# Attention stage: the softmax-sum tiles are shared out anew between GpSimd and Vector, and Vector's row-maximum and reciprocal sequences are spread over several steps

A Trainium2 kernel in raw Bass, reviewed for correctness before it was run.

## The reference

~~~python
import numpy as np
import jax
import jax.numpy as jnp
def _softmax(x, axis=-1):
    return jax.nn.softmax(x, axis=axis)
def _gelu(x):
    return jax.nn.gelu(x, approximate=True)
def _silu(x):
    return jax.nn.silu(x)
def _sigmoid(x):
    return jax.nn.sigmoid(x)
def _layernorm(x, axis=-1, eps=1e-05):
    m = jnp.mean(x, axis=axis, keepdims=True)
    v = jnp.var(x, axis=axis, keepdims=True)
    return (x - m) / jnp.sqrt(v + eps)
def _scatter_add(tgt, idx, src, axis=0):
    return tgt.at[idx].add(src)
def _segment_sum(src, seg, n):
    return jax.ops.segment_sum(src, seg, n)
kernel_name = 'mk_cond_seq_d1_seqx_r2_4a9d24'
def setup_inputs(seed: int=0):
    np.random.seed(seed)
    _w = jnp.asarray
    def _rec_inputs():
        import jax
        import jax.numpy as jnp
        _rk = jax.random.key(seed)
        x = 7.22e-05 + 1 * jax.random.normal(jax.random.fold_in(_rk, 1), (2, 2048, 512), jnp.float32)
        _lenS = 2048 - jax.random.randint(jax.random.fold_in(_rk, 7), (2,), 0, max(1, 2048 // 4) + 1, jnp.int32)
        _lenS2 = 2048 - jax.random.randint(jax.random.fold_in(_rk, 8), (2,), 0, max(1, 2048 // 4) + 1, jnp.int32)
        cond_1024 = 0.0061147 + 1.02565 * jax.random.normal(jax.random.fold_in(_rk, 11), (2, 512), jnp.float32)
        return (x, cond_1024)
    x, cond_1024 = _rec_inputs()
    def _L0_cond_setup():
        import jax, jax.numpy as jnp
        import numpy as np
        B, L, D, NH, MLP = (4, 1024, 512, 16, 2048)
        KD = D // NH
        EPS = 1e-05
        def layer_norm(x, scale=None):
            mu = jnp.mean(x, axis=-1, keepdims=True)
            var = jnp.var(x, axis=-1, keepdims=True)
            y = (x - mu) * jax.lax.rsqrt(var + EPS)
            return y * scale if scale is not None else y
        def rotary_pos_emb(x):
            dim, seq = (x.shape[-1], x.shape[-2])
            inv_freqs = 10000.0 ** (-jnp.arange(0, dim, 2, dtype=jnp.float32) / dim)
            grid = jnp.arange(seq, dtype=jnp.float32)[:, None] * inv_freqs[None, :]
            sin = jnp.repeat(jnp.sin(grid), 2, axis=-1)
            cos = jnp.repeat(jnp.cos(grid), 2, axis=-1)
            x1, x2 = (x[..., ::2], x[..., 1::2])
            xs = jnp.stack([-x2, x1], axis=-1).reshape(x.shape)
            return x * cos + xs * sin
        key = jax.random.key(seed)
        ks = jax.random.split(key, 11)
        def lin(k, fan_in, fan_out):
            return jax.random.normal(k, (fan_in, fan_out), jnp.float32) / np.sqrt(fan_in)
        return {'x': jax.random.normal(ks[0], (B, L, D), jnp.float32), 't_emb': jax.random.normal(ks[1], (B, 1, D), jnp.float32), 'w_scale': lin(ks[2], D, D), 'w_offset': lin(ks[3], D, D), 'wq': lin(ks[4], D, D), 'wk': lin(ks[5], D, D), 'wv': lin(ks[6], D, D), 'wo': lin(ks[7], D, D), 'mlp_ln_scale': jnp.ones((D,), jnp.float32), 'w1': lin(ks[8], D, MLP), 'w2': lin(ks[9], MLP, D)}
    _L0_cond_all = _L0_cond_setup()
    _L0_cond_in = {k: v for k, v in _L0_cond_all.items() if k in ('w_scale', 'w_offset', 'wq', 'wk', 'wv', 'wo', 'mlp_ln_scale', 'w1', 'w2')}
    del _L0_cond_all
    return {'x': x, 'cond_1024': cond_1024, 'L0_cond_w_scale': _L0_cond_in['w_scale'], 'L0_cond_w_offset': _L0_cond_in['w_offset'], 'L0_cond_wq': _L0_cond_in['wq'], 'L0_cond_wk': _L0_cond_in['wk'], 'L0_cond_wv': _L0_cond_in['wv'], 'L0_cond_wo': _L0_cond_in['wo'], 'L0_cond_mlp_ln_scale': _L0_cond_in['mlp_ln_scale'], 'L0_cond_w1': _L0_cond_in['w1'], 'L0_cond_w2': _L0_cond_in['w2']}
def reference(x, cond_1024, L0_cond_w_scale, L0_cond_w_offset, L0_cond_wq, L0_cond_wk, L0_cond_wv, L0_cond_wo, L0_cond_mlp_ln_scale, L0_cond_w1, L0_cond_w2):
    import jax
    import jax.numpy as jnp
    def _L0_cond_ref(x, t_emb, w_scale, w_offset, wq, wk, wv, wo, mlp_ln_scale, w1, w2):
        import jax, jax.numpy as jnp
        import numpy as np
        B, L, D, NH, MLP = (4, 1024, 512, 16, 2048)
        KD = D // NH
        EPS = 1e-05
        def layer_norm(x, scale=None):
            mu = jnp.mean(x, axis=-1, keepdims=True)
            var = jnp.var(x, axis=-1, keepdims=True)
            y = (x - mu) * jax.lax.rsqrt(var + EPS)
            return y * scale if scale is not None else y
        def rotary_pos_emb(x):
            dim, seq = (x.shape[-1], x.shape[-2])
            inv_freqs = 10000.0 ** (-jnp.arange(0, dim, 2, dtype=jnp.float32) / dim)
            grid = jnp.arange(seq, dtype=jnp.float32)[:, None] * inv_freqs[None, :]
            sin = jnp.repeat(jnp.sin(grid), 2, axis=-1)
            cos = jnp.repeat(jnp.cos(grid), 2, axis=-1)
            x1, x2 = (x[..., ::2], x[..., 1::2])
            xs = jnp.stack([-x2, x1], axis=-1).reshape(x.shape)
            return x * cos + xs * sin
        b, l, d = x.shape
        scale = t_emb @ w_scale
        offset = t_emb @ w_offset
        h = layer_norm(x) * scale + offset
        q = h @ wq / jnp.sqrt(jnp.asarray(d, h.dtype))
        q = q.reshape(b, l, NH, KD).transpose(0, 2, 1, 3)
        k = (h @ wk).reshape(b, l, NH, KD).transpose(0, 2, 1, 3)
        v = (h @ wv).reshape(b, l, NH, KD).transpose(0, 2, 1, 3)
        q = rotary_pos_emb(q)
        k = rotary_pos_emb(k)
        logits = jnp.einsum('bhik,bhjk->bhij', q, k)
        a = jax.nn.softmax(logits, axis=-1)
        y = jnp.einsum('bhij,bhjv->bhiv', a, v)
        y = y.transpose(0, 2, 1, 3).reshape(b, l, d)
        x = x + y @ wo
        h2 = layer_norm(x, mlp_ln_scale)
        h2 = jax.nn.gelu(h2 @ w1) @ w2
        return x + h2
    x = _L0_cond_ref(x, cond_1024[:, None, :], L0_cond_w_scale, L0_cond_w_offset, L0_cond_wq, L0_cond_wk, L0_cond_wv, L0_cond_wo, L0_cond_mlp_ln_scale, L0_cond_w1, L0_cond_w2)
    return x
_drawn_inputs = setup_inputs
def setup_inputs(seed=0):
    import zlib
    import numpy as np
    out = dict(_drawn_inputs(seed))
    spreads = {'L0_cond_mlp_ln_scale': (1.0, 0.2)}
    factors = {'L0_cond_w_scale': 2.711, 'L0_cond_wq': 4.07, 'L0_cond_wk': 4.092}
    for name, (base, spread) in spreads.items():
        noise = np.random.default_rng([zlib.crc32(name.encode()), seed]).standard_normal(out[name].shape)
        drawn = base * np.exp(spread * noise) if base else spread * noise
        out[name] = jnp.asarray(drawn.astype(out[name].dtype))
    for name, factor in factors.items():
        out[name] = (out[name] * factor).astype(out[name].dtype)
    return out
~~~

## The kernel before

This version passed the check below.

Parts that the change does not touch are left out, as marked.

~~~python
from contextlib import ExitStack
import numpy as np
import concourse.bass as bass
from concourse import mybir
F32 = mybir.dt.float32
F32R = mybir.dt.float32r
ALU = mybir.AluOpType
ACT = mybir.ActivationFunctionType
AX = mybir.AxisListType
P = 128
BATCH, SEQ, D, HEADS, MLP = 2, 2048, 512, 16, 2048
KD = D // HEADS
EPS = 1e-5
T = BATCH * SEQ
CH = 512
NCHUNK = T // CH
TT = CH // P
CT = D // P
FT = MLP // P
G = P // KD
JT = SEQ // P
IC = SEQ // CH
NATT = BATCH * CT * IC
HI, LO = 0, 1
# ... lines 25 to 30 left out
def qkv_stage(nc, x, cond, w_scale, w_offset, wq, wk, wv, cos, sin, ident, qk_d, v_d):
    ctx = ExitStack()
    with ctx:
        def sb(name, shape, dt=F32):
            return ctx.enter_context(nc.sbuf_tensor("a_" + name, shape, dt))
        def sem(name):
            return ctx.enter_context(nc.semaphore("a_" + name))
        XR = 2
        RR = 2
        SR = 4
        TILES = 2 * CT
        BANKS = TILES + TT
        PR = 4
# ... lines 44 to 65 left out
        proj = ctx.enter_context(nc.psum_tensor("a_proj", [P, PR, CH], F32))
        turned = ctx.enter_context(nc.psum_tensor("a_turned", [P, CT, CH], F32))
# ... lines 68 to 94 left out
        with nc.Block() as block:
# ... lines 96 to 135 left out
            def _(act):
# ... lines 137 to 149 left out
                def split_w(n):
                    act.wait_ge(w_in_loaded[n % 2], 16 * (n // 2 + 1))
                    for k in range(CT):
                        act.activation(w[:, n - 2, HI, k], w_in[:, n % 2, k], ACT.Copy).then_inc(w_hi, 1)
                norm_std(0)
                modulate(0, 0)
                for n in (2, 3, 4):
                    split_w(n)
                def chunk(c, par, i, last):
                    if not last:
                        norm_std(c + 1)
                    for m in range(TILES):
# ... lines 162 to 164 left out
                        act.activation(raw[:, m % RR], proj[:, m % PR], ACT.Copy,
                                       scale=float(D) ** -0.5 if m < CT else 1.0).then_inc(proj_out, 1)
                        if m:
                            high(c, m - 1)
                    high(c, TILES - 1)
                    if not last:
                        modulate(c + 1, (i + par) // 2)
                    for a in range(TT):
# ... lines 173 to 175 left out
                def high(c, m):
                    s = m % SR
                    act.wait_ge(rot_done, TILES * c + m + 1 + RR)
                    act.wait_ge(rot_stored[s], 16 * (TILES // SR * c + m // SR) + 16)
                    act.activation(rot_s[:, s, HI], rot[:, m % RR], ACT.Copy).then_inc(rot_hi, 1)
                chunks_in_pairs(act, NCHUNK // 2, chunk)
            @block.vector
            def _(dve):
# ... lines 184 to 188 left out
                def norm(c, par):
# ... lines 190 to 199 left out
                    for a in range(TT):
                        nc.vector.tensor_scalar(xn[:, a], x_in[:, par, a], mv[:, a, 0:1], rstd[:, a:a + 1],
                                                ALU.subtract, ALU.mult).then_inc(xn_done, 1)
                def split_h(c, par):
                    for k in range(CT):
                        dve.wait_ge(h_full_done, CT * c + k + 1)
                        nc.vector.tensor_copy(h[:, par, HI, k], h_full[:, k % 2]).then_inc(h_hi, 1)
                        dve.wait_ge(h_hi, CT * c + k + 1)
                        nc.vector.tensor_tensor(h[:, par, LO, k], h_full[:, k % 2], h[:, par, HI, k].bitcast(F32),
                                                ALU.subtract).then_inc(h_split, 1)
                norm(0, 0)
                split_h(0, 0)
                for n in (2, 3, 4):
                    for k in range(CT):
                        dve.wait_ge(w_hi, CT * (n - 2) + k + 1)
                        nc.vector.tensor_tensor(w[:, n - 2, LO, k], w_in[:, n % 2, k], w[:, n - 2, HI, k].bitcast(F32),
                                                ALU.subtract).then_inc(w_lo, 1)
                dve.wait_ge(consts_in, 64)
                def chunk(c, par, i, last):
                    if not last:
                        norm(c + 1, 1 - par)
                    at = (c % IC) * CH
                    for m in range(TILES):
# ... lines 223 to 233 left out
                        nc.vector.tensor_tensor(rot[:, s], swap[:, s], by_cos[:, s], ALU.add).then_inc(rot_done, 1)
                    if not last:
                        split_h(c + 1, 1 - par)
                chunks_in_pairs(dve, NCHUNK // 2, chunk)
            @block.gpsimd
            def _(pool):
# ... lines 240 to 242 left out
                def low(c, m):
                    pool.wait_ge(rot_hi, TILES * c + m + 1)
                    s = m % SR
                    nc.gpsimd.tensor_tensor(rot_s[:, s, LO], rot[:, m % RR], rot_s[:, s, HI].bitcast(F32),
                                            ALU.subtract).then_inc(rot_lo, 1)
                def chunk(c, par, i, last):
                    at = (c % IC) * CH
# ... lines 250 to 260 left out
            def _(pe):
# ... lines 262 to 270 left out
                def turn(c):
                    pe.wait_ge(xn_done, (TT + 1) * (c + 2))
                    for k in range(CT):
                        for a in range(TT):
                            mm = pe.transpose(turned[:, k, a * P:(a + 1) * P], xn[:, a, k * P:(k + 1) * P], id_t[:])
                        mm.then_inc(turned_done, 1)
                pe.wait_ge(mod_done, 1)
                turn(0)
                def chunk(c, par, i, last):
                    pe.wait_ge(h_split, CT * (c + 1) + 2)
                    for m in range(TILES):
                        wi = m // CT
                        pe.wait_ge(w_lo, CT * (wi + 1))
                        pe.wait_ge(proj_out, BANKS * c + m + 1)
                        cols = bass.ds((m % CT) * P, P)
                        for k in range(CT):
                            for n, (x1, x2) in enumerate(((HI, HI), (HI, LO), (LO, HI))):
                                mm = pe.matmul(proj[:, m % PR], w[:, wi, x1, k, cols], h[:, par, x2, k],
                                               start=k == 0 and n == 0, stop=k == CT - 1 and n == 2)
                        mm.then_inc(proj_done, 1)
                    if not last:
                        turn(c + 1)
                    pe.wait_ge(w_lo, 3 * CT)
                    for a in range(TT):
                        pe.wait_ge(proj_out, BANKS * c + TILES + a + 1)
                        rows = bass.ds(a * P, P)
                        for k in range(CT):
                            for n, (x1, x2) in enumerate(((HI, HI), (HI, LO), (LO, HI))):
                                mm = pe.matmul(proj[:, (TILES + a) % PR], h[:, par, x1, k, rows], w[:, 2, x2, k],
                                               start=k == 0 and n == 0, stop=k == CT - 1 and n == 2)
                        mm.then_inc(proj_done, 1)
                chunks_in_pairs(pe, NCHUNK // 2, chunk)
def attention_stage(nc, qk_d, v_d, ident, y_d):
    ctx = ExitStack()
    with ctx:
        def sb(name, shape, dt=F32):
            return ctx.enter_context(nc.sbuf_tensor("b_" + name, shape, dt))
        def sem(name):
            return ctx.enter_context(nc.semaphore("b_" + name))
        ROWS = 3 * KD
        UNITS = G * TT
        AHEAD = 4
        ER = 8
        TURN_AT = 13
        OUT_AT = 2
        POOL_TILES = (0, 1, 3, 5, 6, 8, 9, 10, 12, 13)
        DVE_TILES = (2, 4, 7, 11)
        PE_TILES = tuple(t for t in range(JT) if t not in POOL_TILES + DVE_TILES)
        POOL_ADDS = len(POOL_TILES) - 1
        DVE_ADDS = G * (len(DVE_TILES) - 1)
        BANKS = 3
        SLOTS = G * JT + 2
        WIDE_SLOTS = 2 * UNITS + 1
        HALF = SEQ // 2
        k_main = sb("k_main", [ROWS + 2, G, SEQ], F32R)
        k_max = sb("k_max", [ROWS, G, SEQ], F32R)
        q_max = sb("q_max", [ROWS, G, CH], F32R)
        q_main = sb("q_main", [ROWS + 2, 2, G, CH], F32R)
        v_t = sb("v_t", [P, JT, P])
        weight = sb("weight", [P, ER, G, CH])
        sum_pool = sb("sum_pool", [P, 2, G, CH])
        sum_dve = sb("sum_dve", [P, G, CH])
        ones = sb("ones", [P, KD])
        id_t = sb("id_t", [P, P])
        half_max = sb("half_max", [P, UNITS, 2])
        top = sb("top", [P, UNITS])
        top_s = sb("top_s", [P, 2, UNITS], F32R)
        top_row = sb("top_row", [UNITS, 2, P])
        y_raw = sb("y_raw", [P, CH])
        sum_turned = sb("sum_turned", [P, CH // KD, KD])
        inverse_c = sb("inverse_c", [P, CH // KD])
        inverse = sb("inverse", [P, CH])
        y_out = sb("y_out", [P, 2, CH])
        logits = ctx.enter_context(nc.psum_tensor("b_logits", [P, BANKS, CH], F32))
        wide = ctx.enter_context(nc.psum_tensor("b_wide", [P, 2, HALF], F32))
        y_ps = ctx.enter_context(nc.psum_tensor("b_y_ps", [P, CH], F32))
        id_in = sem("id_in")
        consts = sem("consts")
        q_main_in = [sem(f"q_main_in{i}") for i in range(2)]
        q_max_in = [sem(f"q_max_in{g}") for g in range(G)]
        k_max_in = [sem(f"k_max_in{g}") for g in range(G)]
        kv_in = [sem(f"kv_in{j}") for j in range(IC)]
        top_in = [sem(f"top_in{i}") for i in range(2)]
        main_done = sem("main_done")
        exp_done = sem("exp_done")
        wide_done = sem("wide_done")
        wide_read = sem("wide_read")
        top_done = sem("top_done")
        y_steps = sem("y_steps")
        pool_sum = sem("pool_sum")
        dve_sum = sem("dve_sum")
        y_copied = sem("y_copied")
# ... lines 363 to 365 left out
        def slot(n, s, g):
            last = isinstance(n, int) and n == NATT - 1
            return 2 + SLOTS * n + G * s + g + (2 if (s, g) >= (TURN_AT, 2) and not last else 0)
        def turn_slot(n, part):
            return 2 + SLOTS * n + G * TURN_AT + 2 + part
        def bank(n, s, g):
            return slot(n if isinstance(n, int) else 0, s, g) % BANKS
        def wide_slot(n, s, half):
            before = 2 * (UNITS + AHEAD) - 1 + WIDE_SLOTS * n
            with_sums = s > OUT_AT or (s == OUT_AT and half) or (isinstance(n, int) and n == 0)
            return before + 2 * s + half + (1 if with_sums else 0)
        def sums_slot(n):
            if isinstance(n, int) and n >= NATT - 2:
                return wide_slot(NATT - 2, UNITS - AHEAD - 1, 1) + 1 + n - (NATT - 2)
            return wide_slot(n + 1, OUT_AT, 1) - 1
        def pair_of(n, par, s, half):
            return wide_slot(n if isinstance(n, int) else 2 + par, s, half) % 2
        def sums_pair(n, par):
            return sums_slot((n if isinstance(n, int) else 2 + par) - 1) % 2
        def adds_of(tiles, t):
            return max(tiles.index(t), 1)
        def has_unit(s, left):
            return left > (1 if s + AHEAD >= UNITS else 0)
        def chunks(eng, chunk):
            chunk(0, 0, 0, NATT - 1)
            chunk(1, 1, 0, NATT - 2)
            with eng.Fori(1, NATT // 2 - 1) as i:
                chunk(2 * i, 0, i, NATT)
                chunk(2 * i + 1, 1, i, NATT)
            chunk(NATT - 2, 0, NATT // 2 - 1, 1)
            chunk(NATT - 1, 1, NATT // 2 - 1, 0)
        def stack(name, n):
            for r, part in enumerate((HI, HI, LO) if name == "q" else (HI, LO, HI)):
                src = qk_d[0 if name == "q" else 1][n][part]
                yield slice(r * KD, (r + 1) * KD), src.rearrange("(g d) t -> d g t", d=KD)
        with nc.Block() as block:
            @block.sync
            def _(sp):
# ... lines 404 to 409 left out
                def load_k_max(quad, g):
                    for r, part in enumerate((HI, LO, HI)):
                        src = qk_d[1][bass.ds(IC * quad, IC), part, g * KD:(g + 1) * KD, :].rearrange("j d t -> d j t")
                        sp.dma_start(k_max[r * KD:(r + 1) * KD, g].bitcast(F32).rearrange("d (j t) -> d j t", t=CH),
                                     src).then_inc(k_max_in[g], 16)
# ... lines 415 to 417 left out
                def load_kv(quad, j):
                    for rows, src in stack("k", IC * quad + j):
                        sp.dma_start(k_main[rows, :, j * CH:(j + 1) * CH].bitcast(F32), src).then_inc(kv_in[j], 16)
                    src = v_d[bass.ds((quad // CT) * JT + TT * j, TT), :, bass.ds((quad % CT) * P, P)]
                    sp.dma_start(v_t[:, TT * j:TT * (j + 1)], src.rearrange("j p d -> p j d")).then_inc(kv_in[j], 16)
                def load_top(par):
                    for part in (HI, LO):
                        row = q_main[ROWS + part:ROWS + part + 1, par].bitcast(F32)
                        sp.dma_start(row.rearrange("o g (i t) -> o (g i) t", t=P), top_row[:, part]).then_inc(top_in[par], 16)
                def store_y(quad, ic, par):
                    sp.dma_start(y_d[(quad // CT) * (IC * CT) + ic * CT + quad % CT], y_out[:, par]).then_inc(y_stored[par], 16)
# ... lines 429 to 438 left out
                load_top(0)
                def chunk(n, ic, left):
                    par = ic % 2
                    quad = n // IC
                    if left:
                        sp.wait_ge(main_done, 2 + SLOTS * n)
                        load_q_main(n + 1, 1 - par)
                    for g in range(G):
                        if left > 1:
                            last_unit = TT * (g + 1) - 1
                            sp.wait_ge(wide_done, wide_slot(n, last_unit - AHEAD, 1) + 1 if g else wide_slot(n, 0, 0))
                            load_q_max(n + 2, g)
                            if ic == IC - 2:
                                load_k_max(quad + 1, g)
                        if g == 1 and not (isinstance(n, int) and n == 0):
                            sp.wait_ge(y_done, n + 1)
                            store_y(quad if ic else quad - 1, (ic - 1) % IC, 1 - par)
                        if g and left and ic == IC - 1:
                            sp.wait_ge(y_steps, JT * n + TT * g + ER)
                            load_kv(quad + 1, g - 1)
                    if left:
                        sp.wait_ge(exp_done, turn_slot(n, 1) + 1 + BANKS)
                        load_top(1 - par)
                        if ic == IC - 1:
                            sp.wait_ge(y_steps, JT * (n + 1) + ER)
                            load_kv(quad + 1, IC - 1)
                for ic in range(IC):
                    chunk(ic, ic, NATT)
                with sp.Fori(1, NATT // IC - 1) as quad:
                    for ic in range(IC):
                        chunk(IC * quad + ic, ic, NATT)
                for ic in range(IC):
                    chunk(NATT - IC + ic, ic, IC - 1 - ic)
                sp.wait_ge(y_done, NATT + 1)
                store_y(NATT // IC - 1, IC - 1, 1)
                for s in y_stored:
                    sp.wait_ge(s, 16 * NATT // 2 + 16)
            @block.scalar
            def _(act):
                act.sem_inc(exp_done, BANKS)
                act.sem_inc(y_copied, 1)
                def turned(k, part, b):
                    act.wait_ge(main_done, k + 1)
                    act.activation(top_row[:, part], logits[0:UNITS, b, 0:P], ACT.Copy).then_inc(exp_done, 1)
                def copy_y(n):
                    act.wait_ge(y_steps, JT * (n + 1) + ER)
                    act.wait_ge(y_done, n + 1)
                    act.activation(y_raw[:], y_ps[:], ACT.Copy).then_inc(y_copied, 1)
                for part in (HI, LO):
                    turned(part, part, part)
                def chunk(n, par, i, left):
                    for s in range(JT):
                        act.wait_ge(y_steps, JT * n + s + 1)
                        old, when = (s - ER) % JT, n - (s < ER)
                        if old in POOL_TILES:
                            act.wait_ge(pool_sum, POOL_ADDS * when + adds_of(POOL_TILES, old) + POOL_ADDS)
                        if old in DVE_TILES:
                            act.wait_ge(dve_sum, DVE_ADDS * when + G * adds_of(DVE_TILES, old) + DVE_ADDS)
                        if old in PE_TILES and not (isinstance(when, int) and when < 0):
                            act.wait_ge(wide_read, sums_slot(when) + 3)
                        for g in range(G):
                            if g == 2 and s == 0 and not (isinstance(n, int) and n == 0):
                                copy_y(n - 1)
                            if g == 2 and s == TURN_AT and left:
                                for part in (HI, LO):
                                    turned(turn_slot(n, part), part, turn_slot(0, part) % BANKS)
                            act.wait_ge(main_done, slot(n, s, g) + 1)
                            act.activation(weight[:, s % ER, g], logits[:, bank(n, s, g)], ACT.Exp).then_inc(exp_done, 1)
                chunks(act, chunk)
                copy_y(NATT - 1)
            @block.vector
            def _(dve):
                dve.sem_inc(wide_read, 2)
                dve.sem_inc(dve_sum, DVE_ADDS)
                nc.vector.memset(ones[:], 1.0).then_inc(consts, 1)
                nc.vector.memset(k_main[ROWS:ROWS + 2].bitcast(F32), -1.0).then_inc(consts, 1)
                def maximum(k, pair, u, half):
                    dve.wait_ge(wide_done, k + 1)
                    nc.vector.reduce_max(half_max[:, u, half:half + 1], wide[:, pair], AX.X).then_inc(wide_read, 1)
                def add(n, k, g):
                    t = DVE_TILES[k]
                    dve.wait_ge(exp_done, slot(n, t, g) + 1 + BANKS)
                    if k > 1:
                        dve.wait_ge(dve_sum, DVE_ADDS * (n + 1) + G * (k - 2) + g + 1)
                    first = weight[:, DVE_TILES[0] % ER, g] if k == 1 else sum_dve[:, g]
                    nc.vector.tensor_tensor(sum_dve[:, g], first, weight[:, t % ER, g], ALU.add).then_inc(dve_sum, 1)
                def tops(n, k):
                    dve.wait_ge(wide_read, k + 3)
                    nc.vector.tensor_tensor(top[:], half_max[:, :, 0], half_max[:, :, 1], ALU.max).then_inc(top_done, 1)
                    dve.wait_ge(top_done, 3 * n + 1)
                    nc.vector.tensor_copy(top_s[:, HI], top[:]).then_inc(top_done, 1)
                    dve.wait_ge(top_done, 3 * n + 2)
                    nc.vector.tensor_tensor(top_s[:, LO], top[:], top_s[:, HI].bitcast(F32), ALU.subtract).then_inc(top_done, 1)
                def turn_sums(n, pair):
                    dve.wait_ge(wide_done, sums_slot(n) + 1)
                    nc.vector.transpose(sum_turned[:].rearrange("p b c -> p (b c)"), wide[:, pair, 0:CH]).then_inc(wide_read, 1)
                def invert_sums(n):
                    dve.wait_ge(wide_read, sums_slot(n) + 3)
                    dve.wait_ge(y_done, n + 1)
                    nc.vector.reciprocal(inverse_c[:], sum_turned[:, :, 0]).then_inc(inv_steps, 1)
                    dve.wait_ge(inv_steps, 2 * n + 1)
                    nc.vector.transpose(inverse[:].rearrange("p (b c) -> p b c", c=KD),
                                        inverse_c[:].unsqueeze(2).broadcast_to([P, CH // KD, KD])).then_inc(inv_steps, 1)
                for u in range(UNITS + AHEAD):
                    if u == UNITS:
                        tops(0, 2 * UNITS - 1)
                    for half in range(2):
                        maximum(2 * u + half, half, u % UNITS, half)
                def chunk(n, par, i, left):
                    adds = [(k, g) for k in range(1, len(DVE_TILES)) for g in range(G)]
                    for s in range(JT):
                        for half in range(2):
                            if has_unit(s, left):
                                maximum(wide_slot(n, s, half), pair_of(n, par, s, half), (s + AHEAD) % UNITS, half)
                            if adds and DVE_TILES[adds[0][0]] < s and (half == 0 or len(adds) >= JT - s):
                                add(n, *adds.pop(0))
                            if s == OUT_AT and half == 0 and not (isinstance(n, int) and n == 0):
                                turn_sums(n - 1, sums_pair(n, par))
                            if s == OUT_AT and half == 1 and not (isinstance(n, int) and n == 0):
                                invert_sums(n - 1)
                        if left and s + AHEAD == UNITS - 1:
                            tops(n + 1, wide_slot(n, s, 1))
                chunks(dve, chunk)
                turn_sums(NATT - 1, sums_slot(NATT - 1) % 2)
                invert_sums(NATT - 1)
            @block.gpsimd
            def _(pool):
                pool.sem_inc(pool_sum, POOL_ADDS)
                pool.sem_inc(y_done, 1)
                def finish(n, par, i):
                    pool.wait_ge(y_copied, n + 2)
                    pool.wait_ge(y_stored[par], 16 * i + 16)
                    pool.wait_ge(inv_steps, 2 * n + 2)
                    nc.gpsimd.tensor_tensor(y_out[:, par], y_raw[:], inverse[:], ALU.mult).then_inc(y_done, 1)
                def chunk(n, par, i, left):
                    for k, t in enumerate(POOL_TILES[1:], 1):
                        if k == 2 and not (isinstance(n, int) and n == 0):
                            finish(n - 1, 1 - par, i - 1 + par)
                        pool.wait_ge(exp_done, slot(n, t, G - 1) + 1 + BANKS)
                        if k == 1:
                            if not (isinstance(n, int) and n < 2):
                                pool.wait_ge(wide_read, sums_slot(n - 2) + 3)
                        else:
                            pool.wait_ge(pool_sum, POOL_ADDS * n + k - 1 + POOL_ADDS)
                        first = weight[:, POOL_TILES[0] % ER] if k == 1 else sum_pool[:, par]
                        nc.gpsimd.tensor_tensor(sum_pool[:, par], first, weight[:, t % ER], ALU.add).then_inc(pool_sum, 1)
                chunks(pool, chunk)
                finish(NATT - 1, 1, NATT // 2 - 1)
            @block.tensor
            def _(pe):
                pe.sem_inc(y_steps, ER)
                pe.wait_ge(consts, 2)
                pe.wait_ge(id_in, 16)
                def max_half(k, pair, n, u, half, parts=(0, 1)):
                    g, a = u // TT, u % TT
                    if a == 0 and half == parts[0] == 0:
                        pe.wait_ge(q_max_in[g], 48 * (n + 1))
                        pe.wait_ge(k_max_in[g], 48 * (n // IC + 1))
                    if parts[0] == 0:
                        pe.wait_ge(wide_read, k + 1)
                    for part in parts:
                        at = half * HALF + part * CH
                        mm = pe.matmul(wide[:, pair, part * CH:(part + 1) * CH], q_max[:, g, a * P:(a + 1) * P],
                                       k_max[:, g, at:at + CH], start=True, stop=True)
                    if parts[-1]:
                        mm.then_inc(wide_done, 1)
                def turn(k, n, part, b):
                    if part == 0:
                        pe.wait_ge(top_done, 3 * (n + 1))
                    pe.wait_ge(exp_done, k + 1)
                    pe.transpose(logits[0:UNITS, b, 0:P], top_s[:, part].bitcast(F32), id_t[:]).then_inc(main_done, 1)
                def main(n, par, s, g):
                    pe.wait_ge(exp_done, slot(n, s, g) + 1)
                    pe.matmul(logits[:, bank(n, s, g)], k_main[:, g, s * P:(s + 1) * P], q_main[:, par, g],
                              start=True, stop=True).then_inc(main_done, 1)
                def with_v(n, s):
# ... lines 615 to 617 left out
                    for g in range(G):
                        head = slice(g * KD, (g + 1) * KD)
                        mm = pe.matmul(y_ps[head], v_t[:, s, head], weight[:, s % ER, g], start=s == 0, stop=s == JT - 1)
                    mm.then_inc(y_steps, 1)
                def sums(n, par, pair):
                    pe.wait_ge(wide_read, sums_slot(n) + 1)
                    pe.wait_ge(dve_sum, DVE_ADDS * (n + 1) + DVE_ADDS)
                    pe.wait_ge(pool_sum, POOL_ADDS * (n + 1) + POOL_ADDS)
                    parts = [weight[:, t % ER] for t in PE_TILES] + [sum_dve, sum_pool[:, par]]
                    for k, part in enumerate(parts):
                        for g in range(G):
                            mm = pe.matmul(wide[g * KD:(g + 1) * KD, pair, 0:CH], ones[:], part[:, g],
                                           start=k == 0, stop=k == len(parts) - 1)
                    mm.then_inc(wide_done, 1)
                for u in range(UNITS + AHEAD):
                    if u == UNITS + 2:
                        for part in (HI, LO):
                            turn(part, 0, part, part)
                    for half in range(2):
                        max_half(2 * u + half, half, u // UNITS, u % UNITS, half)
                def chunk(n, par, i, left):
                    first = isinstance(n, int) and n == 0
                    def max_of_step(s, half, parts=(0, 1)):
                        if has_unit(s, left):
                            u = s + AHEAD
                            max_half(wide_slot(n, s, half), pair_of(n, par, s, half), n + 1 + u // UNITS, u % UNITS, half, parts)
                    pe.wait_ge(q_main_in[par], 48 * (i + 1))
                    pe.wait_ge(top_in[par], 32 * (i + 1))
                    for s in range(JT):
                        if s % TT == 0:
                            pe.wait_ge(kv_in[s // TT], 64 * (n // IC + 1))
# ... lines 649 to 652 left out
                        if s:
                            with_v(n, s - 1)
                        elif not first:
                            with_v(n - 1, JT - 1)
                        if s == OUT_AT and not first:
                            sums(n - 1, 1 - par, sums_pair(n, par))
                        if s == TURN_AT and left:
                            for part in (HI, LO):
                                turn(turn_slot(n, part), n + 1, part, turn_slot(0, part) % BANKS)
                        main(n, par, s, 2)
                        main(n, par, s, 3)
                        max_of_step(s, 1)
                chunks(pe, chunk)
                with_v(NATT - 1, JT - 1)
                sums(NATT - 1, 1, sums_slot(NATT - 1) % 2)
def mlp_stage(nc, x, y_d, wo, ln_scale, w1, w2, ident, out):
    ctx = ExitStack()
    with ctx:
        def sb(name, shape, dt=F32):
            return ctx.enter_context(nc.sbuf_tensor("c_" + name, shape, dt))
        def sem(name):
            return ctx.enter_context(nc.semaphore("c_" + name))
        SPLIT_AT = {2: 0, 4: 1, 6: 2, 8: 3}
        WO_AT = {4: 0, 6: 1, 8: 2, 10: 3}
        ADD_AT = {5: 0, 7: 1, 9: 2, 11: 3}
        NORM_AT = 12
        PIECES = CT + CT * CT + FT
        GROUP = CT + FT // CT
# ... lines 681 to 696 left out
        up_ps = ctx.enter_context(nc.psum_tensor("c_up_ps", [P, 2, CH], F32))
        aux_ps = ctx.enter_context(nc.psum_tensor("c_aux_ps", [P, 2, CH], F32))
        out_ps = ctx.enter_context(nc.psum_tensor("c_out_ps", [P, TT, D], F32))
# ... lines 700 to 726 left out
        y_v = y_d.rearrange("(c q) p t -> c p q t", q=CT)
        pieces = [(wo[k * P:(k + 1) * P, :], wo_s[:, HI, k], wo_s[:, LO, k]) for k in range(CT)]
        for j in range(CT):
            cols = slice(j * D, (j + 1) * D)
# ... lines 731 to 745 left out
        with nc.Block() as block:
# ... lines 747 to 786 left out
            def _(act):
# ... lines 788 to 796 left out
                def h_high(c):
                    for k in range(CT):
                        act.wait_ge(turned, CT * c + k + 1)
                        act.activation(h[:, HI, k], aux_ps[:, k % 2], ACT.Copy, scale=scale[:, k:k + 1]).then_inc(h_hi, 1)
                for k in range(CT):
                    piece_high(k)
# ... lines 803 to 806 left out
                def chunk(c, par):
                    for f in range(FT):
# ... lines 809 to 813 left out
                        act.wait_ge(down_done, n + 1)
                        act.activation(act_s[:, f % 2, HI], act_f[:, f % 2], ACT.Copy).then_inc(act_hi, 1)
                        if is_first(c) and f < CT - 1:
                            for k in group(f + 1):
# ... lines 818 to 824 left out
            def _(dve):
# ... lines 826 to 830 left out
                def piece_low(k):
                    dve.wait_ge(piece_hi, k + 1)
                    nc.vector.tensor_tensor(pieces[k][2], x1[:, 1, k % TT], pieces[k][1].bitcast(F32), ALU.subtract).then_inc(piece_lo, 1)
                def split_y(c, a):
                    dve.wait_ge(y_in[a], 16 * (c + 1))
                    dve.wait_ge(wo_done, TT * c + a + 1)
                    src = xn[:, a].rearrange("p (q t) -> p q t", q=CT)
                    nc.vector.tensor_copy(y_s[:, a % 2, HI], src).then_inc(y_hi, 1)
                    dve.wait_ge(y_hi, TT * c + a + 1)
                    nc.vector.tensor_tensor(y_s[:, a % 2, LO], src, y_s[:, a % 2, HI].bitcast(F32), ALU.subtract).then_inc(y_split, 1)
                def add_x(c, par, a):
                    if a == 0:
# ... lines 843 to 850 left out
                def norm(c, par):
# ... lines 852 to 854 left out
                    for a in range(TT):
                        nc.vector.tensor_scalar(xn[:, a], x1[:, par, a], mv[:, a, 0:1], rstd[:, a:a + 1],
                                                ALU.subtract, ALU.mult).then_inc(xn_done, 1)
                def h_low(c):
                    for k in range(CT):
                        dve.wait_ge(h_hi, CT * c + k + 1)
                        nc.vector.scalar_tensor_tensor(h[:, LO, k], aux_ps[:, k % 2], scale[:, k:k + 1], h[:, HI, k].bitcast(F32),
                                                       ALU.mult, ALU.subtract).then_inc(h_split, 1)
                for k in range(CT):
                    piece_low(k)
# ... lines 865 to 874 left out
                def chunk(c, par):
                    more = not is_last(c)
                    for f in range(FT):
                        n = FT * c + f
                        dve.wait_ge(act_hi, n + 1)
                        nc.vector.tensor_tensor(act_s[:, f % 2, LO], act_f[:, f % 2], act_s[:, f % 2, HI].bitcast(F32),
                                                ALU.subtract).then_inc(act_split, 1)
                        if is_first(c) and f < CT - 1:
                            for k in group(f + 1):
# ... lines 884 to 897 left out
            def _(pe):
# ... lines 899 to 901 left out
                TERMS = ((HI, HI), (HI, LO), (LO, HI))
# ... lines 903 to 960 left out
def tables():
    inv = np.float32(10000.0) ** (-np.arange(0, KD, 2, dtype=np.float32) / np.float32(KD))
    grid = np.repeat(inv.astype(np.float32), 2)[:, None] * np.arange(SEQ, dtype=np.float32)[None, :]
    sign = np.tile(np.array([-1.0, 1.0], np.float32), KD // 2)[:, None]
    return np.tile(np.cos(grid), (G, 1)), np.tile(np.sin(grid) * sign, (G, 1)), np.eye(P, dtype=np.float32)
def layer_kernel(nc, x, cond, w_scale, w_offset, wq, wk, wv, wo, ln_scale, w1, w2, cos, sin, ident, out):
    qk_d = nc.dram_tensor("qk_scratch", (2, NATT, 2, P, CH), F32, kind="Internal").ap()
    v_d = nc.dram_tensor("v_scratch", (T // P, P, D), F32, kind="Internal").ap()
    y_d = nc.dram_tensor("y_scratch", (NATT, P, CH), F32, kind="Internal").ap()
# ... lines 970 to 972 left out
def kernel(x, cond_1024, L0_cond_w_scale, L0_cond_w_offset, L0_cond_wq, L0_cond_wk, L0_cond_wv, L0_cond_wo,
# ... lines 974 to 986 left out
    for name, a in inputs.items():
        a = np.ascontiguousarray(a)
        arrays[f"in_{name}"] = a
        args.append(nc.dram_tensor(f"in_{name}", a.shape, mybir.dt.from_np(a.dtype), kind="ExternalInput").ap())
    out = nc.dram_tensor("out_0", (BATCH, SEQ, D), F32, kind="ExternalOutput").ap()
# ... lines 992 to 994 left out
~~~

## The change

The change moves part of the softmax-denominator work from the Vector engine to GpSimd: eleven key tiles are now summed on GpSimd, three on Vector and two on TensorE. It also breaks up two chains of dependent Vector instructions, the split of the row maxima into high and low parts and the reciprocal followed by its transpose. Other Vector work then runs between the links, so Vector waits less on its own semaphores. At most one sum add is issued per step, and none in the step that carries the split.

~~~diff
--- before.py
+++ after.py
@@ -312,10 +312,10 @@
         AHEAD = 4
         ER = 8
         TURN_AT = 13
         OUT_AT = 2
-        POOL_TILES = (0, 1, 3, 5, 6, 8, 9, 10, 12, 13)
-        DVE_TILES = (2, 4, 7, 11)
+        POOL_TILES = (0, 1, 2, 4, 5, 7, 8, 9, 11, 12, 13)
+        DVE_TILES = (3, 6, 10)
         PE_TILES = tuple(t for t in range(JT) if t not in POOL_TILES + DVE_TILES)
         POOL_ADDS = len(POOL_TILES) - 1
         DVE_ADDS = G * (len(DVE_TILES) - 1)
         BANKS = 3
@@ -521,47 +521,57 @@
                     if k > 1:
                         dve.wait_ge(dve_sum, DVE_ADDS * (n + 1) + G * (k - 2) + g + 1)
                     first = weight[:, DVE_TILES[0] % ER, g] if k == 1 else sum_dve[:, g]
                     nc.vector.tensor_tensor(sum_dve[:, g], first, weight[:, t % ER, g], ALU.add).then_inc(dve_sum, 1)
-                def tops(n, k):
-                    dve.wait_ge(wide_read, k + 3)
-                    nc.vector.tensor_tensor(top[:], half_max[:, :, 0], half_max[:, :, 1], ALU.max).then_inc(top_done, 1)
-                    dve.wait_ge(top_done, 3 * n + 1)
-                    nc.vector.tensor_copy(top_s[:, HI], top[:]).then_inc(top_done, 1)
-                    dve.wait_ge(top_done, 3 * n + 2)
-                    nc.vector.tensor_tensor(top_s[:, LO], top[:], top_s[:, HI].bitcast(F32), ALU.subtract).then_inc(top_done, 1)
+                def tops(n, k, part):
+                    if part is None:
+                        dve.wait_ge(wide_read, k + 3)
+                        nc.vector.tensor_tensor(top[:], half_max[:, :, 0], half_max[:, :, 1], ALU.max).then_inc(top_done, 1)
+                    elif part == HI:
+                        dve.wait_ge(top_done, 3 * n + 1)
+                        nc.vector.tensor_copy(top_s[:, HI], top[:]).then_inc(top_done, 1)
+                    else:
+                        dve.wait_ge(top_done, 3 * n + 2)
+                        nc.vector.tensor_tensor(top_s[:, LO], top[:], top_s[:, HI].bitcast(F32), ALU.subtract).then_inc(top_done, 1)
                 def turn_sums(n, pair):
                     dve.wait_ge(wide_done, sums_slot(n) + 1)
                     nc.vector.transpose(sum_turned[:].rearrange("p b c -> p (b c)"), wide[:, pair, 0:CH]).then_inc(wide_read, 1)
                 def invert_sums(n):
                     dve.wait_ge(wide_read, sums_slot(n) + 3)
                     dve.wait_ge(y_done, n + 1)
                     nc.vector.reciprocal(inverse_c[:], sum_turned[:, :, 0]).then_inc(inv_steps, 1)
+                def turn_inverse(n):
                     dve.wait_ge(inv_steps, 2 * n + 1)
                     nc.vector.transpose(inverse[:].rearrange("p (b c) -> p b c", c=KD),
                                         inverse_c[:].unsqueeze(2).broadcast_to([P, CH // KD, KD])).then_inc(inv_steps, 1)
                 for u in range(UNITS + AHEAD):
                     if u == UNITS:
-                        tops(0, 2 * UNITS - 1)
+                        for part in (None, HI, LO):
+                            tops(0, 2 * UNITS - 1, part)
                     for half in range(2):
                         maximum(2 * u + half, half, u % UNITS, half)
                 def chunk(n, par, i, left):
                     adds = [(k, g) for k in range(1, len(DVE_TILES)) for g in range(G)]
                     for s in range(JT):
                         for half in range(2):
                             if has_unit(s, left):
                                 maximum(wide_slot(n, s, half), pair_of(n, par, s, half), (s + AHEAD) % UNITS, half)
-                            if adds and DVE_TILES[adds[0][0]] < s and (half == 0 or len(adds) >= JT - s):
+                            if adds and DVE_TILES[adds[0][0]] < s and half == 0 and s != UNITS - AHEAD:
                                 add(n, *adds.pop(0))
                             if s == OUT_AT and half == 0 and not (isinstance(n, int) and n == 0):
                                 turn_sums(n - 1, sums_pair(n, par))
                             if s == OUT_AT and half == 1 and not (isinstance(n, int) and n == 0):
                                 invert_sums(n - 1)
-                        if left and s + AHEAD == UNITS - 1:
-                            tops(n + 1, wide_slot(n, s, 1))
+                            if s == OUT_AT + 1 and half == 0 and not (isinstance(n, int) and n == 0):
+                                turn_inverse(n - 1)
+                            if left and (s, half) == (UNITS - AHEAD - 1, 1):
+                                tops(n + 1, wide_slot(n, s, 1), None)
+                            if left and s == UNITS - AHEAD:
+                                tops(n + 1, None, half)
                 chunks(dve, chunk)
                 turn_sums(NATT - 1, sums_slot(NATT - 1) % 2)
                 invert_sums(NATT - 1)
+                turn_inverse(NATT - 1)
             @block.gpsimd
             def _(pool):
                 pool.sem_inc(pool_sum, POOL_ADDS)
                 pool.sem_inc(y_done, 1)
~~~

## The check

The check is the build for the chip, then a run in the instruction-level simulator with its race detector on. The run must end, and the outputs must be finite and agree with the reference within bounds. The ways it can end:

A. it passes
B. a data race: two accesses to the same memory (SBUF, PSUM or DRAM) that nothing orders, a PSUM bank conflict among them
C. a semaphore race: a wait that different increments can meet, or an increment or clear that is not ordered with a wait and can change what the wait sees
D. deadlock or hang: instructions wait on each other for ever, whether the build finds the cycle, the simulator stops, or the run times out
E. NaN or inf turns up in an output or on the way
F. wrong values: finite, but they differ from the reference by more than the check allows
G. a read of memory that was never written or still holds another tile's data, or an access out of bounds
H. the build refuses the kernel: no space, an operand or instruction that the hardware rules do not allow, or a check of the builder such as low-precision accumulation
I. the chip stops the program with an error

## The review, before the run

Constants: JT=16, UNITS=16, AHEAD=4, ER=8, G=4, NATT=32. After the change POOL_ADDS=10, DVE_ADDS=8 and PE_TILES=(14, 15).

**Tile cover.** Pool holds 0,1,2,4,5,7,8,9,11,12,13, Vector 3,6,10 and PE 14,15. Each of the 16 tiles appears once.

**Vector adds per chunk.** There are eight entries. The condition `DVE_TILES[adds[0][0]] < s and half == 0 and s != UNITS - AHEAD` fires at s=7,8,9,10 for k=1 and at s=11,13,14,15 for k=2. That is exactly eight, so `dve_sum` rises by DVE_ADDS every trip. The k=2 wait, `DVE_ADDS * (n + 1) + g + 1`, names the k=1 add of the same g.

**Weight ring.**
- Tile 11 overwrites tile 3 and tile 14 overwrites tile 6. Both wait for `G * 1` adds, complete at Vector step 10.
- Tile 2 of the next chunk overwrites tile 10 and waits for all eight adds, complete at step 15.
- Tile 10 overwrites tile 2 and waits for pool add 2, which follows `finish(n - 1)`.
- Slots 6 and 7 still wait on `wide_read, sums_slot(when) + 3`.

**Deadlock.**
- ACT step 10 needs `finish(n - 1)`, which needs `inv_steps` 2n. The second increment now comes at Vector step 3, half 0, which needs only PE's step-3 maxima.
- ACT step 11 needs the Vector add at step 10, which needs PE's step-10 half-0 maxima and the exps of tile 6. Neither needs ACT step 11.
- PE's turn at step 13 waits for `top_done` 3(n+2). The LO part follows the maximum of (12,1), which PE issues at the end of step 12.
- SP waits for `y_done` only after loading q_max group 1, and `finish` does not depend on SP's later loads.

**Inverse.** `invert_sums` still waits for `y_done` n+1 before `turn_inverse` writes `inverse`, so the previous `finish` has read it. `turn_inverse` waits for `inv_steps` 2n+1 before reading `inverse_c`. The tail calls it too, giving 64 increments against the last wait of 64.

**sum_dve and sum_pool.** The first new Vector add, at step 7, follows `turn_sums` at step 2, whose `wide_done` wait covers PE's reads. `sum_pool` keeps its two buffers and the `sums_slot(n - 2) + 3` wait.

**Row maxima.** The preamble runs None, HI, LO in order. In a chunk, None runs after the maximum of (11,1) and waits for its read. HI and LO run at step 12 with waits 3n+1 and 3n+2. With left=1 there are no maxima at step 12, but the split still runs. With left=0 it is skipped.

**Least trusted place.** The maximum of (12,0) writes `half_max[:, 0, 0:1]`, because (12+4)%16=0. The instruction just before it, `tensor_tensor(top[:], half_max[:, :, 0], ...)`, reads that cell.

Formerly the wait for `top_done` 3n+1 stood between them. Now only the wait for `wide_done` does. PE gave that after `wide_read` k+1, which covers the maximum of (11,0) and not the `top` read. No semaphore orders the pair, only Vector program order.

It is a write after a read on one engine. The Trainium skill's VectorE page describes a pipeline that starts the next operation after the last one empties, and measures stale results only for reads after writes. A strict detector could still report it. The maximum of (12,1) follows the HI wait and is covered.

`top` and `top_s` are reused only after PE's turn and later `wide_done` values, as before.

**Rest.** PSUM layout, shapes and dtypes are unchanged. Only the order of fp32 additions differs, which is negligible.

Every count closes, and the one unsynchronised pair is a same-engine write after read, which in-order execution makes safe.

Chances: A 64%, B 25%, C 2%, D 4%, E 1%, F 2%, G 1%, H 1%, I 0%.

Forecast: A

## The result

The version failed with a data race.

~~~text
RaceCondition: Single-core race (core 0)
WRITE(b_half_max) without proper synchronization with prior op READ(b_half_max) which is DVE instruction #448, but this WRITE is only synchronized with DVE instructions through #447.
Prior Instruction I-5197 : DVE TensorTensor wait:S[b_wide_read]>=66 out=[dt.float32@b_top_set:[[16, 128], [1, 16]]] in=[dt.float32@b_half_max_set:[[32, 128], [2, 16]], dt.float32@b_half_max_set+1:[[32, 128], [2, 16]]] op=AluOpType.max  update:S[b_top_done]++1
Current Instruction I-5199 : DVE TensorReduce wait:S[b_wide_done]>=65 out=[dt.float32@b_half_max_set:[[32, 128], [1, 1]]] in=[dt.float32@b_wide_set:[[2048, 128], [1, 1024]]] op=AluOpType.max axis=AxisListType.X  update:S[b_wide_read]++1
~~~

## The repair

A later version passed the same check. Against the failing version:

~~~diff
--- before.py
+++ after.py
@@ -549,30 +549,33 @@
                             tops(0, 2 * UNITS - 1, part)
                     for half in range(2):
                         maximum(2 * u + half, half, u % UNITS, half)
                 def chunk(n, par, i, left):
                     adds = [(k, g) for k in range(1, len(DVE_TILES)) for g in range(G)]
                     for s in range(JT):
                         for half in range(2):
                             if has_unit(s, left):
                                 maximum(wide_slot(n, s, half), pair_of(n, par, s, half), (s + AHEAD) % UNITS, half)
-                            if adds and DVE_TILES[adds[0][0]] < s and half == 0 and s != UNITS - AHEAD:
+                            last_unit = (s, half) == (UNITS - AHEAD - 1, 1)
+                            if last_unit and left:
+                                tops(n + 1, wide_slot(n, s, 1), None)
+                            if adds and DVE_TILES[adds[0][0]] < s and (last_unit or half == 0 and abs(s - UNITS + AHEAD + 0.5) > 1):
                                 add(n, *adds.pop(0))
+                            if last_unit and left:
+                                tops(n + 1, None, HI)
+                            if s == UNITS - AHEAD and half == 0 and left:
+                                tops(n + 1, None, LO)
                             if s == OUT_AT and half == 0 and not (isinstance(n, int) and n == 0):
                                 turn_sums(n - 1, sums_pair(n, par))
                             if s == OUT_AT and half == 1 and not (isinstance(n, int) and n == 0):
                                 invert_sums(n - 1)
                             if s == OUT_AT + 1 and half == 0 and not (isinstance(n, int) and n == 0):
                                 turn_inverse(n - 1)
-                            if left and (s, half) == (UNITS - AHEAD - 1, 1):
-                                tops(n + 1, wide_slot(n, s, 1), None)
-                            if left and s == UNITS - AHEAD:
-                                tops(n + 1, None, half)
                 chunks(dve, chunk)
                 turn_sums(NATT - 1, sums_slot(NATT - 1) % 2)
                 invert_sums(NATT - 1)
                 turn_inverse(NATT - 1)
             @block.gpsimd
             def _(pool):
                 pool.sem_inc(pool_sum, POOL_ADDS)
                 pool.sem_inc(y_done, 1)
                 def finish(n, par, i):
~~~

## Which parts matter

Each of these was run through the same check:

- only the part of the repair at lines 558 to 560 (from `if adds and DVE_TILES[adds[0][0]] < s and half == 0 and s != UNITS - A`) of the failing version: failed with a data race ("RaceCondition: Single-core race (core 0) / WRITE(b_top) without proper synchronization with prior op READ(b_top) which is DVE instruction #449, but this WRITE is only synchronized with DVE instructions through #447. / Prior Instruction I-5199 : DVE TensorCopy wait:S[b_top_done]>=4 out=[dt.float32r@b_top_s_set:[[32, 128], [1, 16]]] in=[dt.float32@b_top_set:[[16, 128], [1, 16]]]  update:S[b_top_done]++1")
- only the part of the repair at lines 566 to 569 (from `if left and (s, half) == (UNITS - AHEAD - 1, 1):`) of the failing version: deadlocked ("DeadlockException: Deadlock detected! / simulate(): machine quiescent with 11 timeline(s) still parked — deadlock: /   core 0 I-2897: parked on SemWait { wait: SyncWait { sync_type: semaphore, id: 150, ant_name: Some("b_exp_done"), wait_mode: sem_ge_imm, wait_value: Some(61), wait_reg: None }, receive_overhead_ns: 0 }")

## Why

**The fault.** The change split `tops` into three calls and let the next row maximum run between the first two. The lines are these:

- `if left and (s, half) == (UNITS - AHEAD - 1, 1):` issues part None at step 11, half 1.
- `if left and s == UNITS - AHEAD:` issues HI and LO at step 12, each after that half's `maximum`.

Vector's order is therefore maximum (11,1), None, maximum (12,0), HI, maximum (12,1), LO.

None reads all of `half_max`. Maximum (12,0) writes unit (12+4) % 16 = 0, half 0, which is a cell None has just read.

**The numbers.** With n=0, `wide_slot(0, 11, 1)` is 39+22+1+1 = 63. None waits for `wide_read` 63+3 = 66, which is the value in the prior instruction. `wide_slot(0, 12, 0)` is 39+24+1 = 64, and its maximum waits for `wide_done` 65, the value in the current instruction. The race is in the first chunk.

**What orders the pair.** None's own `wide_read` wait covers Vector through maximum (11,1), which is #447. None itself is #448, and it signals only through `top_done`.

Vector first waits for that `top_done` value in HI, one instruction too late. The `wide_done` wait does not help. PE gave it after `wide_read` 65, which covers maximum (11,0), and PE's wait for this chunk's `top_done` comes at step 13. Only Vector's program order separates read and write, and the detector does not accept that.

**The repair.** It moves HI to step 11, half 1, behind None and one add. HI's `dve.wait_ge(top_done, 3 * n + 1)` then precedes maximum (12,0), so None's read has completed before the write. This is a real semaphore order and not a silenced check. LO stays in step 12, after the first maximum; it does not touch `half_max`.

**The partial runs.** The two hunks are one move, and neither passes alone.

With only lines 558 to 560, the new calls are added and the old ones stay. Maximum (11,1) becomes #446, because its step's add moves behind it. None is #447, the add #448 and HI #449. The old None then writes `top` while HI's read is unordered, exactly as printed. HI's wait carries the order through #447, which is what the full repair relies on. The run stops before maximum (12,0), so it does not test the original pair.

With only lines 566 to 569, the calls are removed and nothing replaces them. In PE's code, at step 13, `turn` for n=1 waits for `top_done` 6, but the preamble supplies only 3. ACT, before its step-13 exp of g=2, waits for that transpose. SP, at the end of chunk 0, waits for `exp_done` 57+1+3 = 61. ACT stops at 3+56 = 59. PE's own wait for 61, at tile 14, stands after the turn where it is stuck, so the printed waiter fits SP; the message does not name the engine.

**Not involved.** The new tile shares and the `turn_inverse` split remain in the passing version. The changed condition on `add` places an add between None and HI. No run isolates it, and the ordering argument does not need it. A smaller repair would call HI directly after None and leave the adds alone (not run).

## On a chip

Harm on a chip looks unlikely but is not shown. The Trainium skill's page "VectorE: DVE Perf Modes" describes an engine that starts the next operation once its pipeline empties, but adds that an operation that is not held starts earlier. All operands of this pair start at partition 0, so by the page's model the maximum is not held. The stale data that the page measures between Vector instructions with no wait are in reads after writes. In the code the reader takes 16 pairs per partition, while the writer must reduce 1024 PSUM values before its single write; neither source measures a write after a read without a wait.

## The review in hindsight

The review found the exact pair. It named the `half_max` cell, both instructions, the step, and the lost `top_done` wait, and it showed why `wide_done` does not cover the read. It then chose A and gave B 25%.

The step that went wrong is "the one unsynchronised pair is a same-engine write after read, which in-order execution makes safe." That speaks to whether the chip would compute correctly, and does not settle it, since the page it leaned on says that an operation that is not held starts earlier. The check also runs a race detector, and the forecast rested on this detector accepting program order on one engine, which the review did not show. It had itself written "A strict detector could still report it."

The code gave a hint of strictness. Vector often waits for its own semaphores, as in `dve.wait_ge(wide_read, k + 3)` and `dve.wait_ge(top_done, 3 * n + 1)`, though these order its reads after its own writes. As the review noted, the version that passed had such a wait between this read and the next maximum. Losing every semaphore edge between two accesses to one cell, under a check that looks for such edges, should have decided for B.

The other counts hold: the adds, the weight ring, the reciprocal split and the PE turn were not faulted, and those lines remain in the version that passed, except that the condition on `add` was rewritten and the step-11 add moved from half 0 to half 1.

## What to carry to other kernels

When a chain of dependent instructions is split so that other work can run between its links, list what each displaced wait ordered besides its own chain. Here a wait meant for `top` also ordered the read of `half_max` before the next maximum. This check reported a write after a read on one engine when only program order separated them, so name the semaphore value that proves the earlier read complete. Keep the question of harm on the chip apart from the question of whether the detector has an edge.
